# A change to a kernel

A Trainium2 kernel in raw Bass. Each change is traced through the code before it is run; then its result is given, and at the end why.

## The inputs

From the reference program:

~~~python
kernel_name = 'mk_gnn_resnorm_d4_gnn_r32_6cab62'
~~~

The reference program's inputs, by name, type and shape:

~~~text
x: float32 [3125, 16]
src: int32 [103125]
dst: int32 [103125]
edge_attr_16: float32 [103125, 16]
edge_type_8: int32 [103125]
edge_type_90: int32 [103125]
edge_weight: float32 [103125]
L0_gnn_weight: float32 [16]
L0_gnn_self_loop_weight: float32 []
L1_gnn_W_l: float32 [16, 16]
L1_gnn_b_l: float32 [16]
L1_gnn_W_r: float32 [16, 16]
L2_gnn_edge_emb: float32 [8, 256]
L2_gnn_w_ih: float32 [48, 16]
L2_gnn_w_hh: float32 [48, 16]
L2_gnn_b_ih: float32 [48]
L2_gnn_b_hh: float32 [48]
L3_gnn_Ws: float32 [16, 16]
L3_gnn_Wa: float32 [1, 48]
L3_gnn_weight: float32 [30, 16, 16]
L3_gnn_w_comp: float32 [90, 30]
~~~

## The kernel

This version passes the check below. Parts that the changes do not touch are left out, as marked.

~~~python
import concourse.bass as bass
from concourse import mybir
from contextlib import ExitStack
NODES, EDGES, D = 3125, 103125, 16
P = 128
HI = -(-NODES // P)
GROUPS = 5
BLOCKS = HI // GROUPS
SPAN = BLOCKS * P
PADDED = HI * P
TILES = -(-EDGES // P)
T = 13
FULL = EDGES // (P * T) * T
TAIL = EDGES - FULL * P
BATCHES = TILES // T
TURNS = BATCHES // 2
TYPES, RELS, BASES = 8, 90, 30
PARTS = 3
ROW3 = D + 1
CUT = 30
COLS = [PARTS * D + 1, PARTS * D, PARTS * D, PARTS * 2 * D]
STRIDE = [256, 256, 256, 512]
BANKS = [3, 3, 3, 5]
STAGES = 8
EPS = 1e-5
BY_DMA = [5, 5, 7, 8]
PICKS = [T - n for n in BY_DMA]
PICKED = max(PICKS)
TYPED = max(PICKS[2:])
BY_ACT = [8, 8, T, T]
PICK_BANKS = [2, 2, 1, 1]
PICK_STEP = [128, 128, 80, 80]
CODES = [1, 1, 2, 2]
GD = GROUPS * D
STEP2 = -(-NODES * 2 * P * T // EDGES)
STEP1 = STEP2 // 2
MARGIN = (P - STEP1) // 2
SPREAD = MARGIN + PADDED + 1
class Steps:
    def __init__(self, sem):
        self.sem, self.base, self.at, self.turn = sem, 0, 0, None
    def mark(self, ins):
        ins.then_inc(self.sem, 1)
        self.at += 1
    def value(self):
        return self.base + self.at + (0 if self.turn is None else self.turn)
def gnn_kernel(nc, a, tables, out):
    fp32, bf16, fp16, i32 = mybir.dt.float32, mybir.dt.bfloat16, mybir.dt.float16, mybir.dt.int32
    ALU, ACT, AX = mybir.AluOpType, mybir.ActivationFunctionType, mybir.AxisListType
    assert BATCHES * T == TILES and TURNS * 2 == BATCHES and BLOCKS * GROUPS == HI
    with ExitStack() as ctx:
        def sb(name, shape, dt=fp32):
            return ctx.enter_context(nc.sbuf_tensor(name, shape, dt))
        def sem(name):
            return ctx.enter_context(nc.semaphore(name))
        rows = [sb(f"row_number{k}", [P, TILES]) for k in range(3)]
        code = sb("code", [P, TILES])
        in_group = sb("in_group", [P, TILES, GROUPS], bf16)
        edge_w = sb("edge_w", [P, TILES])
        attr = sb("attr", [P, TILES, D])
        attr_score = sb("attr_score", [P, TILES])
        row_ring = sb("row_ring", [P, 2, T], i32)
        code_ring = sb("code_ring", [P, 2, T])
        gathered_rows = sb("gathered_rows", [P, 2, T, ROW3])
        onehot = sb("onehot", [P, 2, T, BLOCKS * P], bf16)
        moving = sb("moving", [P, 2, T * GROUPS * COLS[3]], bf16)
        score = sb("score", [P, T])
        own_codes = sb("own_codes", [P, 2, T])
        attr_tmp = sb("attr_tmp", [P, T, D])
        message = sb("message", [P, T, 2 * D])
        rest = sb("rest", [P, T, 2 * D])
        room = onehot[:].rearrange("p q t c -> p (q t c)")
        names = ("src", "dst", "type8", "type90", "start", "dst_f", "dst_a", "src_a", "src_code", "window")
        first = {n: room[:, 2 * k * TILES:2 * (k + 1) * TILES].bitcast(i32 if k < 5 else fp32) for k, n in enumerate(names)}
        edge_i, starts = first, first["start"]
        dst_f, dst_a, src_a, src_code, window = (first[n] for n in names[5:])
        lookup = room[:, 0:2 * GROUPS * PICKED * P].rearrange("p (q j e) -> p q j e", q=2, j=GROUPS)
        near_onehot = room[:, 2 * GROUPS * PICKED * P:(2 * GROUPS * PICKED + 2 * T) * P].rearrange("p (q t c) -> p q t c", q=2, t=T)
        code_all = moving[:, :, 0:PICKED * P].bitcast(fp16)
        masked = moving[:, 0, PICKED * P:PICKED * P + 2 * PICKED * GD].bitcast(fp32)
        at = PICKED * P + 2 * PICKED * GD
        product = moving[:, 0, at:at + 2 * TYPED * D * D].bitcast(fp32)
        type_all = moving[:, 1, PICKED * P:(PICKED + 2 * TYPED) * P].bitcast(fp16).rearrange("p (q e) -> p q e", q=2)
        at = (PICKED + 2 * TYPED) * P
        type_lookup = moving[:, 1, at:at + 2 * TYPED * P].rearrange("p (q e) -> p q e", q=2)
        at += 2 * TYPED * P
        distance = moving[:, 1, at:at + T * P]
        gates = moving[:, 0, 0:2 * HI * 4 * D].bitcast(fp32).rearrange("p (h c) -> p h c", h=HI)
        type_f = [moving[:].rearrange("p q c -> p (q c)")[:, 2 * k * TILES:2 * (k + 1) * TILES].bitcast(fp32) for k in range(2)]
        source_x = sb("source_x", [P, TYPED, D])
        source_tmp = sb("source_tmp", [P, TYPED, D])
        type_raw = [sb("emb_rows", [TYPES, D * D]), sb("wrel_by_rel", [RELS, D * D])]
        type_rest = sb("type_rest", [RELS, D * D])
        type_parts = [sb("emb_parts", [TYPES, PARTS, D * D], bf16), sb("wrel_parts", [RELS, PARTS, D * D], bf16)]
        spread = sb("spread", [P, SPREAD])
        xparts = sb("xparts", [P, BLOCKS, PARTS, GD], bf16)
        fold = sb("fold", [2 * PARTS * D, 2 * D])
        fold1 = sb("fold1", [COLS[0], D + 1])
        block_code = sb("block_code", [P, GROUPS])
        bounds = sb("bounds", [P, 2])
        ones = sb("ones", [P, 1])
        far = sb("far", [1, 1], i32)
        parts = sb("parts", [P, 2, T * COLS[3]], bf16)
        cat = sb("cat", [P, HI, 2 * D])
        catT = sb("catT", [P, PADDED])
        blocks = -(-TILES // P)
        codesT = catT[:, 0:3 * blocks * P // 2].bitcast(fp16).rearrange("t (k c p) -> t k c p", k=3, c=blocks)
        agg = sb("agg", [P, HI, D])
        agg2 = sb("agg2", [P, HI, D])
        y = sb("y", [P, HI, D])
        square = sb("square", [P, HI, D])
        mean = sb("mean", [P, HI])
        var = sb("var", [P, HI])
        inv_count = sb("inv_count", [P, HI])
        table2 = spread[:, 0:HI * TYPES * D].rearrange("p (h c) -> p h c", h=HI)
        table3 = attr[:].rearrange("p t d -> p (t d)")[:, 0:STAGES * RELS * ROW3].rearrange("p (s c) -> p s c", s=STAGES)
        diff = sb("diff", [P, P])
        ident = sb("ident", [P, P])
        count_i = sb("count_i", [P, BLOCKS * P], i32)
        count = sb("count", [P, BLOCKS * P], fp16)
        zeros = sb("zeros", [P, 512], bf16)
        eps = sb("eps", [P, 1])
        l0_w = sb("l0_w", [P, D])
        l0_self = sb("l0_self", [P, 1])
        l1_w = sb("l1_w", [2 * D, D])
        l1_b = sb("l1_b", [P, D])
        emb = sb("emb", [D, TYPES, D])
        gate_w = sb("gate_w", [2 * D, 4 * D])
        b_ih = sb("b_ih", [P, 3 * D])
        b_hh = sb("b_hh", [P, 3 * D])
        gate_b = sb("gate_b", [P, 4 * D])
        ws = sb("ws", [D, D])
        waT = sb("waT", [D, 3])
        wa_wide = sb("wa_wide", [D, 3, P])
        score_w = sb("score_w", [D, 1])
        score_wide = sb("score_wide", [P, 3, D])
        bases = sb("bases", [BASES, D, D])
        compT = sb("compT", [BASES, RELS])
        wrel_rows = sb("wrel_rows", [RELS, D * D])
        wrel = sb("wrel", [D, RELS, ROW3])
        sums = ctx.enter_context(nc.psum_tensor("sums", [P, 5 * 512], fp32))
        nodes = ctx.enter_context(nc.psum_tensor("nodes", [P, 3, 512], fp32))
        cleared = sem("cleared")
        loaded = {n: sem(f"loaded_{n}") for n in ("dst", "src", "w", "types", "attr", "weights")}
        iota_done = sem("iota_done")
        const_done = sem("const_done")
        x_loaded = sem("x_loaded")
        dve_step = sem("dve_step")
        act_step = sem("act_step")
        edges_ready = [sem(f"edges_ready{k}") for k in range(3)]
        ring_ready = sem("ring_ready")
        gathered = [[sem(f"gathered{k}_{q}") for q in range(2)] for k in range(4)]
        taken = sem("taken")
        moving_ready = sem("moving_ready")
        added = sem("added")
        sums_ready = sem("sums_ready")
        sums_taken = sem("sums_taken")
        filled = sem("filled")
        emptied = [sem(f"emptied{b}") for b in range(3)]
        cat_ready = sem("cat_ready")
        catT_ready = sem("catT_ready")
        var_ready = sem("var_ready")
        std_ready = sem("std_ready")
        gate_in = sem("gate_in")
        gate_out = sem("gate_out")
        wide_ready = sem("wide_ready")
        wrel_out = sem("wrel_out")
        wrel_saved = sem("wrel_saved")
        wrel_loaded = sem("wrel_loaded")
        wrel_ready = sem("wrel_ready")
        table_part = sem("table_part")
        table_staged = sem("table_staged")
        pool_turn = sem("pool_turn")
        staged_act, staged_dve = sem("staged_act"), sem("staged_dve")
        table1_saved, table2_saved = sem("table1_saved"), sem("table2_saved")
        table3_saved = [sem(f"table3_saved{s}") for s in range(STAGES)]
        stored = sem("stored")
        starts_done = sem("starts_done")
        bounds_ready = sem("bounds_ready")
        far_ready = sem("far_ready")
        codesT_part = sem("codesT_part")
        codesT_saved = sem("codesT_saved")
        xparts_ready = sem("xparts_ready")
        code_all_ready = [sem(f"code_all_ready{q}") for q in range(2)]
        types_ready = sem("types_ready")
        type_parts_ready = sem("type_parts_ready")
        by_rel_loaded = sem("by_rel_loaded")
        windows_ready = sem("windows_ready")
        near_act_step = sem("near_act_step")
        matrices_ready = sem("matrices_ready")
        matrices_taken = sem("matrices_taken")
        lookup_ready = sem("lookup_ready")
        picked = sem("picked")
        mask_done = sem("mask_done")
        picked_taken = sem("picked_taken")
        window_taken = sem("window_taken")
        spread_ready = sem("spread_ready")
        near_step = sem("near_step")
        far_step = sem("far_step")
        def sums_of(layer):
            return sums[:, 0:BLOCKS * STRIDE[layer]].rearrange("p (j c) -> p j c", j=BLOCKS)
        def by_group(t):
            return t.rearrange("p (a j) d -> p j a d", j=BLOCKS)
        def part_of(layer, lo):
            c = COLS[layer]
            return sums_of(layer)[:, :, 0:GROUPS * c].rearrange("p j (a c) -> p j a c", a=GROUPS)[:, :, :, lo:lo + D]
        x = cat[:, :, 0:D]
        XPOSE = -(-HI // 4)
        GATES = -(-HI // 8)
        order = ["wrel", "bounds", "codes0_0", "codes0_1", "score_w", "score_wide", "codes1_0", "codes1_1", "codes2_0", "codes2_1"]
        order += [f"l1_xpose{g}" for g in range(XPOSE)] + ["l1_linear"]
        order += [f"t2_xpose{g}" for g in range(XPOSE)] + [f"t2_rows{g}" for g in range(XPOSE)]
        order += [f"l2_xpose{g}" for g in range(XPOSE)] + [f"l2_gates{g}" for g in range(GATES)]
        order += [f"t3_xpose{g}" for g in range(XPOSE)] + [f"t3_rows{h}_{c}" for h in range(HI) for c in range(3)]
        fill_no = {n: k for k, n in enumerate(order)}
        def picked_rows(layer, q):
            at, n, step = 512 * PICK_BANKS[layer] * q, PICKS[layer], PICK_STEP[layer]
            return sums[:, at:at + n * step].rearrange("p (t c) -> p t c", t=n)[:, :, 0:GD]
        matrices = sums[:, 1024:1024 + TYPED * D * D]
        def window_sums(q, c):
            return nodes[0:c, q, 0:P]
        def folded(h, d):
            at = 512 * (h // T) + d * (h % T) if d == 2 * D else d * h
            return sums[:, at:at + d]
        def bank(name):
            return nodes[:, fill_no[name] % 3, :]
        def four(g):
            return range(4 * g, min(4 * g + 4, HI))
        block = ctx.enter_context(nc.Block())
        @block.sync
        def _(sp):
            def load_edges(tile, name, s, width=1):
                sp.dma_start(tile[:, 0:FULL * width], a[name]).then_inc(s, 16)
                whole = TAIL // T
                sp.dma_start(tile[0:whole, FULL * width:TILES * width],
                             a[name + "_tail"][0:whole * T * width].rearrange("(p t) -> p t", p=whole)).then_inc(s, 16)
                sp.dma_start(tile[whole:whole + 1, FULL * width:(FULL + TAIL - whole * T) * width],
                             a[name + "_tail"][whole * T * width:TAIL * width].rearrange("(p t) -> p t", p=1)).then_inc(s, 16)
# ... lines 239 to 276 left out
            def send_codes(layer):
                n = PICKS[layer] * P
                def send(b, q):
                    at = b * (T * P) + BY_DMA[layer] * P
                    sp.dma_start(code_all[:, q, 0:n], tables["codes"][bass.ds(at, n)].partition_broadcast(P)).then_inc(code_all_ready[q], 16)
                    if CODES[layer] == 2:
                        at = at + (layer - 1) * TILES * P
                        sp.dma_start(type_all[:, q, 0:n], tables["codes"][bass.ds(at, n)].partition_broadcast(P)).then_inc(code_all_ready[q], 16)
# ... lines 285 to 314 left out
        def _(pool):
# ... lines 316 to 336 left out
            for layer in range(4):
# ... lines 338 to 344 left out
                with pool.If_eq(is_far, 0):
                    gather(layer, BY_DMA[layer], True)
                with pool.Else():
                    gather(layer, T, False)
        @block.scalar
        def _(act):
            def evacuate(name, dst, src, done, value):
                act.wait_ge(filled, fill_no[name] + 1)
                nc.scalar.copy(dst, src).then_inc(done, 1)
                act.wait_ge(done, value)
                act.sem_inc(emptied[fill_no[name] % 3], 1)
            def transpose_out(step, rows, base):
                for g in range(XPOSE):
                    n = 128 * len(four(g))
                    evacuate(f"{step}_xpose{g}", catT[0:rows, 512 * g:512 * g + n],
                             bank(f"{step}_xpose{g}")[0:rows, 0:n], catT_ready, base + g + 1)
            near = Steps(near_act_step)
            def near_feed(layer):
                numbers = rows[max(0, layer - 1)]
                def fill(b, q):
                    near.mark(nc.scalar.copy(row_ring[:, q, :], numbers[:, bass.ds(b * T, T)]))
                    near.mark(nc.scalar.copy(code_ring[:, q, :], code[:, bass.ds(b * T, T)]))
                    act.wait_ge(near.sem, near.value())
                    act.sem_inc(ring_ready, 1)
                def windows(b, q):
                    act.wait_ge(added, b + (layer * BATCHES + 1))
                    n = BY_ACT[layer]
                    for t in range(n):
                        last = nc.scalar.activation(distance[:, t * P:(t + 1) * P], count[:, 0:P], ACT.Abs,
                                                    bias=code_ring[:, q, t:t + 1], scale=-1.0)
                    near.mark(last)
                    act.wait_ge(near.sem, near.value())
                    nc.scalar.activation(near_onehot[:, q, 0:n, :].rearrange("p t c -> p (t c)"), distance[:, 0:n * P], ACT.Relu,
                                         bias=1.0, scale=-1.0).then_inc(windows_ready, 1)
# ... lines 379 to 382 left out
                with act.Fori(0, TURNS - 1) as i:
                    near.turn = i * 6
                    for q in range(2):
                        windows(i * 2 + 1 + q, 1 - q)
                        act.wait_ge(gathered[layer][q], i * (16 * BY_DMA[layer]) + 16 * BY_DMA[layer])
                        fill(i * 2 + 2 + q, q)
                assert near.at == 6
                near.base, near.at, near.turn = near.base + 6 * (TURNS - 1), 0, None
                windows(BATCHES - 1, 1)
            def feed(layer):
                with act.If_eq(is_far, 0):
                    near_feed(layer)
                with act.Else():
                    far_feed(layer)
            def far_feed(layer):
                numbers = rows[max(0, layer - 1)]
                with act.Fori(0, TURNS) as i:
                    for q in range(2):
                        act.wait_ge(taken, i * 2 + (layer * BATCHES + q + 1))
                        nc.scalar.copy(row_ring[:, q, :], numbers[:, bass.ds(i * (2 * T) + q * T, T)]).then_inc(act_step, 1)
                        nc.scalar.copy(code_ring[:, q, :], code[:, bass.ds(i * (2 * T) + q * T, T)]).then_inc(act_step, 1)
                        act.wait_ge(act_step, i * 4 + (layer * 2 * BATCHES + 2 * q + 2))
                        act.sem_inc(ring_ready, 1)
            def root(k):
                act.wait_ge(var_ready, k)
                nc.scalar.activation(var[:], var[:], ACT.Sqrt, bias=eps[:], scale=1.0 / D).then_inc(std_ready, 1)
            evacuate("wrel", wrel_rows[:], bank("wrel")[0:RELS, 0:D * D], wrel_out, 1)
            def codes_out(k):
                last, n = TILES % P, -(-TILES // P) - 5
                evacuate(f"codes{k}_0", codesT[:, k, 0:4, :].rearrange("t c p -> t (c p)"), bank(f"codes{k}_0"), codesT_part, 2 * k + 1)
                b = bank(f"codes{k}_1")
                act.wait_ge(filled, fill_no[f"codes{k}_1"] + 1)
                nc.scalar.copy(codesT[:, k, 4:4 + n, :].rearrange("t c p -> t (c p)"), b[:, 0:n * P])
                nc.scalar.copy(codesT[0:last, k, 4 + n, :], b[0:last, n * P:(n + 1) * P]).then_inc(codesT_part, 1)
                act.wait_ge(codesT_part, 2 * k + 2)
                act.sem_inc(emptied[fill_no[f"codes{k}_1"] % 3], 1)
# ... lines 419 to 455 left out
        def _(dve):
            step = Steps(dve_step)
            def link(ins):
                step.mark(ins)
                dve.wait_ge(step.sem, step.value())
            V = nc.vector
# ... lines 462 to 494 left out
            def split_by_span(f, group, rest):
                link(V.tensor_scalar(group, f, float(SPAN), None, ALU.is_ge))
                for k in range(2, GROUPS):
                    link(V.scalar_tensor_tensor(group, f, float(SPAN * k), group, ALU.is_ge, ALU.add))
                link(V.scalar_tensor_tensor(rest, group, -float(SPAN), f, ALU.mult, ALU.add))
# ... lines 500 to 504 left out
            def empty(name, ins_of):
                dve.wait_ge(filled, fill_no[name] + 1)
                link(ins_of(bank(name)))
                dve.sem_inc(emptied[fill_no[name] % 3], 1)
# ... lines 509 to 557 left out
            def tiles_of(b, lo=0, hi=T):
                return bass.ds(b * T + lo, hi - lo)
            def cut_message(layer, b, q, wait_rows, step, between, done):
                gap = [0]
                def link(ins):
                    step.mark(ins)
                    value = step.value()
                    between(gap[0])
                    gap[0] += 1
                    dve.wait_ge(step.sem, value)
# ... lines 568 to 593 left out
            def count_column():
                for q in range(2):
                    V.memset(parts[:, q, 0:T * COLS[0]].rearrange("p (t c) -> p t c", t=T)[:, :, COLS[0] - 1], 1.0)
            def loop_of(step, turns, body):
                step.base, step.at = step.base + step.at, 0
                kind, layer = body.layer_kind
                probe = marks_of[body.layer_kind] + (2 if kind == "near" and BY_ACT[layer] < T else 0)
                with dve.Fori(0, turns) as i:
                    step.turn = i * probe
                    body(i)
                assert step.at == probe, (body.layer_kind, step.at)
                step.base, step.at, step.turn = step.base + turns * probe, 0, None
# ... lines 606 to 629 left out
                def link(ins):
                    step_.mark(ins)
                    dve.wait_ge(step_.sem, step_.value())
# ... lines 633 to 640 left out
            def near_scatter(layer):
                c, by_dma, n = COLS[layer], BY_DMA[layer], PICKS[layer]
                per_load = 16 * CODES[layer]
                loads = sum(16 * k * TURNS for k in CODES[:layer])
                types = (TYPES, RELS)[layer - 2]
                lookups = BLOCKS + CODES[layer] - 1
                by_act = BY_ACT[layer]
                source, source_t = source_x[:, 0:min(n, TYPED), :], source_tmp[:, 0:min(n, TYPED), :]
                prod = product[:, 0:n * D * D] if layer >= 2 else None
                mats = matrices[:, 0:n * D * D] if layer >= 2 else None
                gaps = {0: 6, 1: 5, 2: 8, 3: 9}[layer]
                def link(ins):
                    near.mark(ins)
                    dve.wait_ge(near.sem, near.value())
                def look_up(b, q, turn, lo=0, hi=lookups):
                    if lo == 0 and hi:
                        dve.wait_ge(code_all_ready[q], turn * per_load + (loads + per_load))
                    for k in range(lo, hi):
                        if k < BLOCKS:
                            last = V.tensor_scalar(lookup[:, q, k, 0:n * P], code_all[:, q, 0:n * P],
                                                   block_code[:, k:k + 1], None, ALU.is_equal)
                        else:
                            last = V.tensor_scalar(type_lookup[0:types, q, 0:n * P], type_all[0:types, q, 0:n * P],
                                                   block_code[0:types, 0:1], None, ALU.is_equal)
                        if k == lookups - 1:
                            last.then_inc(lookup_ready, 1)
                def send(b, q, turn, following):
                    def some(k):
                        for t in range(by_act + k * (T - by_act) // gaps, by_act + (k + 1) * (T - by_act) // gaps):
                            V.tensor_scalar(near_onehot[:, q, t, :], count[:, 0:P], own_codes[:, q, t:t + 1], None, ALU.is_equal)
                        if following:
                            look_up(b + 2, q, turn + 1, -(-k * lookups // gaps), -(-(k + 1) * lookups // gaps))
                    def link(ins, k):
                        near.mark(ins)
                        value = near.value()
                        if k is not None:
                            some(k)
                        dve.wait_ge(near.sem, value)
# ... lines 679 to 709 left out
                def add_window(b, q, turn):
                    dve.wait_ge(added, b + (layer * BATCHES + 3))
                    at = bass.ds(turn * STEP2 + q * STEP1, P)
                    V.tensor_tensor(spread[0:c, at], spread[0:c, at], window_sums(q, c), ALU.add).then_inc(window_taken, 1)
# ... lines 714 to 724 left out
                def turn(i):
                    for q in range(2):
                        add_window(i * 2 + q, q, i)
                        send(i * 2 + 2 + q, q, i + 1, True)
# ... lines 729 to 753 left out
            def scatter(layer):
                with dve.If_eq(is_far, 0):
                    near_scatter(layer)
                with dve.Else():
                    far_scatter(layer)
            def wide(t, n=D):
                return t.unsqueeze(1).to_broadcast([P, HI, n])
            def each(t):
                return t.unsqueeze(2).to_broadcast([P, HI, D])
            def norm(layer, ready):
                link(V.tensor_reduce(mean[:], y[:], AX.X, ALU.add))
                link(V.tensor_scalar(mean[:], mean[:], 1.0 / D, None, ALU.mult))
                link(V.tensor_tensor(y[:], y[:], each(mean[:]), ALU.subtract))
                link(V.tensor_tensor(square[:], y[:], y[:], ALU.mult))
                V.tensor_reduce(var[:], square[:], AX.X, ALU.add).then_inc(var_ready, 1)
                dve.wait_ge(std_ready, layer + 1)
                link(V.reciprocal(mean[:], var[:]))
                link(V.tensor_tensor(x, y[:], each(mean[:]), ALU.mult))
                dve.sem_inc(cat_ready, 1)
# ... lines 773 to 836 left out
            def start(name):
                n = fill_no[name]
                if n >= 3:
                    pe.wait_ge(emptied[n % 3], n // 3)
                return bank(name)
            def transpose(step, rows):
                for g in range(XPOSE):
                    b = start(f"{step}_xpose{g}")
                    for k, h in enumerate(four(g)):
                        last = nc.tensor.transpose(b[0:rows, k * P:(k + 1) * P], cat[:, h, 0:rows], ident[:])
                    last.then_inc(filled, 1)
# ... lines 848 to 865 left out
                def pick(b, q):
                    pe.wait_ge(lookup_ready, b + (layer * BATCHES + 1))
                    pe.wait_ge(picked_taken, b + (layer * BATCHES + 1))
                    for t in range(n):
                        for j in range(BLOCKS):
                            for k in range(PARTS):
                                last = nc.tensor.matmul(picked_rows(layer, q)[:, t, :], lookup[:, q, j, t * P:(t + 1) * P], xparts[:, j, k, :],
                                                        start=j == 0 and k == 0, stop=j == BLOCKS - 1 and k == PARTS - 1)
                    last.then_inc(picked, 1)
                def pick_matrices(b, q):
                    if layer < 2:
                        return
                    types = (TYPES, RELS)[layer - 2]
                    pe.wait_ge(matrices_taken, b + ((layer - 2) * BATCHES + 1))
                    for t in range(n):
                        for k in range(PARTS):
                            last = nc.tensor.matmul(matrices[:, t * D * D:(t + 1) * D * D], type_lookup[0:types, q, t * P:(t + 1) * P],
                                                    type_parts[layer - 2][:, k, :], start=k == 0, stop=k == PARTS - 1)
                    last.then_inc(matrices_ready, 1)
                def add(b, q):
                    pe.wait_ge(windows_ready, b + (layer * BATCHES + 1))
                    pe.wait_ge(window_taken, b + (layer * BATCHES + 1))
                    pe.wait_ge(moving_ready, b + (layer * BATCHES + 1))
                    for t in range(T):
                        last = nc.tensor.matmul(window_sums(q, c), parts[:, q, t * c:(t + 1) * c], near_onehot[:, q, t, :],
                                                start=t == 0, stop=t == T - 1)
                    last.then_inc(added, 1)
# ... lines 893 to 910 left out
            def scatter(layer):
                if layer:
                    pe.wait_ge(sums_taken, layer)
                with pe.If_eq(is_far, 0):
                    near_scatter(layer)
                with pe.Else():
                    far_scatter(layer)
# ... lines 918 to 924 left out
            def codes(k, numbers):
                for g in range(2):
                    b = start(f"codes{k}_{g}")
                    for m, t in enumerate(range(4 * g * P, min(4 * (g + 1) * P, TILES), P)):
                        n = min(P, TILES - t)
                        last = nc.tensor.transpose(b[0:n, m * P:(m + 1) * P], numbers[:, t:t + n], ident[:])
                    last.then_inc(filled, 1)
# ... lines 932 to 984 left out
def kernel(**inputs):
# ... lines 986 to 991 left out
    def give(name, x):
        x = _np.ascontiguousarray(x)
        arrays[f"in_{name}"] = x
        given[name] = nc.dram_tensor(f"in_{name}", x.shape, _mybir.dt.from_np(x.dtype), kind="ExternalInput").ap()
# ... lines 996 to 1013 left out
    tables = {
        "wrel": nc.dram_tensor("wrel_flat", (RELS * D * D,), f32).ap(),
        "codes": nc.dram_tensor("edge_codes", (3 * TILES * P,), _mybir.dt.float16).ap(),
        "rows1": nc.dram_tensor("rows1", (PADDED, D), f32).ap(),
        "rows2": nc.dram_tensor("rows2", (PADDED * TYPES, D), f32).ap(),
        "rows3": nc.dram_tensor("rows3", (PADDED * RELS, ROW3), f32).ap(),
    }
    out = nc.dram_tensor("out_0", (NODES, D), f32, kind="ExternalOutput").ap()
# ... lines 1022 to 1025 left out
~~~

## The check

Each version is built for the chip and then run in the instruction-level simulator with its race detector on. The run must end, and the outputs must be finite and agree with the reference within bounds. A version can fail by a data race, a semaphore race, a deadlock, NaN or inf, wrong values, a read of memory that it has not written, or a refusal by the build. The simulator fills memory that was never written with NaN and refuses most reads of bytes that still belong to an earlier tile.

## Change 1, to the kernel above

~~~diff
--- before.py
+++ after.py
@@ -23,11 +23,11 @@
 BANKS = [3, 3, 3, 5]
 STAGES = 8
 EPS = 1e-5
-BY_DMA = [5, 5, 7, 8]
+BY_DMA = [5,5,7,7]
 PICKS = [T - n for n in BY_DMA]
 PICKED = max(PICKS)
 TYPED = max(PICKS[2:])
-BY_ACT = [8, 8, T, T]
+BY_ACT = [10,10,T,T]
 PICK_BANKS = [2, 2, 1, 1]
 PICK_STEP = [128, 128, 80, 80]
 CODES = [1, 1, 2, 2]
~~~

### Trace

1. Hunks.
- `BY_DMA` layer 3 goes from 8 to 7. This touches the gather count, `gathered[3]`, `PICKS`, `code_all`, `type_all`, `lookup`, `type_lookup`, picked rows and matrices in `sums`.
- `BY_ACT` layers 0 and 1 go from 8 to 10. This touches the ACT/DVE split of `near_onehot`, `distance`, and the `T - by_act` loop.

2. Derived constants. `PICKS` was [8,8,6,5] and is now [8,8,6,6]. `PICKED` stays 8 and `TYPED = max(PICKS[2:])` stays 6. Every buffer and alias sized by them keeps its address, so SBUF does not grow. Closed by `TYPED = max(PICKS[2:])`.

3. Do six layer-3 picks fit PSUM?
- `picked_rows(3, q)` starts at 512*q with step 80: 6*80 = 480 fp32, inside bank q. The last `GD` slice is columns 400 to 479.
- `matrices[:, t * D * D:(t + 1) * D * D]` starts at 1024. The sixth is columns 2304 to 2559, the second half of bank 4; `sums` has 2560 columns. Each 256-column output stays in one bank.
- The fifth and sixth matrices share bank 4. The groups run one after another, each with `start=k == 0`. The Trainium skill's PSUM page says a first matmul clears bits over the bank but leaves data, and the earlier group is complete by then. It fits.

4. Do six picks fit the SBUF aliases?
- `moving` has 13*5*96 = 6240 elements per half. In half 1, `type_all` ends at 2560, `type_lookup` at 4096 and `distance` at 5760.
- In half 0, `masked` ends at 1024+1280 = 2304 and `product` at 5376.
- `source_x[:, 0:min(n, TYPED), :]` takes all six rows, and `prod` takes 1536 of its 1536 fp32 values. All in bounds.

5. Who writes the sixth code tile? `send_codes(3)` has n = 768, starting at `b * (T * P) + 7 * P`, so it covers tiles 7..12. The second load adds `2 * TILES * P`. For the last batch, b = 61 (806/13 = 62 batches), the second load ends at element 3*806*128, exactly the size of `edge_codes`. `look_up` reads 0:768 after `per_load` = 32. Loads per turn remain two, so the `code_all_ready` totals do not move. Written before read.

6. Gather counts. Pool calls `gather(layer, BY_DMA[layer], True)`. ACT waits `i * (16 * BY_DMA[layer]) + 16 * BY_DMA[layer]`: 112 at i=0, 1680 at i=14, 3360 at i=29. The bodies of `gather` and the row wait in `cut_message` are left out; the printed producer call and consumer wait share the constant. The far branch still gathers T, chosen at run time.

7. ACT windows for layers 0 and 1. Now n = 10, so `distance[:, 0:1280]` is written out of 1664 columns, and slots 0..9 of `near_onehot[:, q]` are filled. The values are Abs(code - column), then Relu(1 - distance): 1 on equality and 0 for any integer distance of at least 1. bf16 rounding of larger distances cannot bring them below 1. The Abs results are ordered by the mark on `last` and `act.wait_ge(near.sem, near.value())`; ACT is strict FIFO, and the mark count per batch is independent of n.

8. Are slots filled exactly once? DVE ranges are `by_act + k * (T - by_act) // gaps` with three tiles left. For gaps = 6 the offsets are 0,0,1,1,2,2,3. For gaps = 5 they are 0,0,1,1,2,3. They join without overlap at 10 and end at 13, given a call per gap; the calls lie partly in left-out lines, but the `gaps` constants are unchanged. `probe` adds 2 when `BY_ACT[layer] < T`; 10 < 13 keeps that true, so DVE marks do not shift.

9. Slots 8 and 9 change writer. Could ACT overwrite what PE still reads? `add` makes one `added` increment per batch, and DVE's read of batch b's result waits `b + (layer * BATCHES + 3)`, which implies a base of two. ACT's wait at b+1 therefore needs batches through b-2 complete, the last reader of the same q. PE reads after `windows_ready`, raised by the one Relu covering slots 0..9. Closed for every b.

10. Could ACT collide with early `first[...]` data in `room`? `near_onehot` starts at 10240, and each name has 1612 elements. q=0 slots 8,9 are 11264..11519, in `dst_a` and `src_a`; q=1 slots 8,9 are 12928..13183, in `src_code`. ACT's slots 0..7 already overlap all three (10240..11263 and 11904..12927), except that `src_a` and `src_code` are reached through q=1. That first ordering lies in left-out lines; nothing printed shows a gap for q=0's two slots, which ACT writes before q=1's.

11. Weighing. Sizes, counts and the slot split all follow the constants. The riskiest new access is ACT's write of slots 8 and 9; in steady state `act.wait_ge(added, ...)` closes it, with its start resting on unseen lines. The full use of bank 4 stays in bounds. The forecast is a pass.

Verdict before the run: it passes the check (chance of passing: 89 in 100).

### Result

The version passed the check.

## Why change 1 passed

A near version failed with a data race:

~~~text
PsumBankConflict: PSUM bank conflict (core 0): DVE READ(sums) and the earlier PE WRITE(sums) both use PSUM bank 2, partitions 0-31, and nothing orders them: the earlier instruction is PE instruction #185 and engine DVE is only synchronized with PE instructions through #162.
Prior Instruction I-4488 :  PE Matmult out=[dt.float32@sums_set+1152:[[2560, 128], [1, 80]]] in=[dt.bfloat16@xparts_set+560:[[1200, 128], [1, 80]], dt.bfloat16@onehot_set+8192:[[16640, 128], [1, 128]]] start_tensor_calc=False stop_tensor_calc=False tile_size=(128, 128) tile_position=(0, 0) 
[cut]
~~~

From that version to this one:

~~~diff
--- before.py
+++ after.py
@@ -24,9 +24,9 @@
 STAGES = 8
 EPS = 1e-5
-BY_DMA = [4,4,7,7]
+BY_DMA = [5,5,7,7]
 PICKS = [T - n for n in BY_DMA]
 PICKED = max(PICKS)
 TYPED = max(PICKS[2:])
-BY_ACT = [6,6,T,T]
+BY_ACT = [10,10,T,T]
 PICK_BANKS = [2, 2, 1, 1]
 PICK_STEP = [128, 128, 80, 80]
~~~

The fit that separates the two versions is `picked_rows` in layers 0 and 1. It starts at `512 * PICK_BANKS[layer] * q`, which is 1024*q, and takes `n * step` columns. Eight picks times 128 make exactly 1024 columns, so q=0 fills banks 0 and 1 and q=1 banks 2 and 3. `BY_DMA` of 5 keeps `PICKS` at 8.

The near version's 4 gives nine picks, 1152 columns. The ninth pick of q=0 then lies at columns 1024 to 1103, in bank 2, where q=1 begins. The message's PE write at `sums_set+1152` is q=1, tile 1. Its `lookup` offset 8192 agrees: 5760 + 2304 + 128, with PICKED 9. The DVE read is likely the q=0 rows including the ninth; the message does not name that instruction. DVE is synchronized with PE only through #162, not #185.

The rule is the message's and the PSUM page's: two engines on one bank and quadrant need an order, whatever the columns. `PICK_BANKS` supplies separation only while the picks fit.

In layer 3, six picks take 480 of 512 columns, and six matrices end at 2560, the end of `sums`. `BY_ACT` does not enter the picked addresses.

On a chip. No chip run of this version is shown, and a pass in the simulator leaves that open.

The trace in hindsight. The forecast was right. Step 2 decided it for layers 0 and 1 by finding their `PICKS` still 8; step 3 decided layer 3's banks. Neither stated that eight picks at a step of 128 leave no room for a ninth in two banks. Recounted: 480 columns, the matrix end at 2560, the second load's end at 3*806*128, waits of 112, 1680 and 3360, and the `near_onehot` slots 11264 to 11519 and 12928 to 13183.

Steps 6, 8 and 10 rested partly on left-out lines: the `gather` body and row wait, the calls per gap, and the first ordering against `room`. The pass settles these for the path and schedule simulated; whether both branches of `is_far` ran is not shown.

To carry over. When a change moves how many tiles are picked into PSUM, multiply picks by column step and compare with the banks reserved per ring slot. One pick over the edge puts two engines on one bank, even where total space still fits.
